# A change to a kernel

A Trainium2 kernel in raw Bass. Each change is traced through the code before it is run; then its result is given, and at the end why.

## The inputs

From the reference program:

~~~python
kernel_name = 'mk_prb_d1_jaxref_r8_664e59'
_drawn_inputs = setup_inputs
def setup_inputs(seed: int=0):
    np.random.seed(seed)
    _w = jnp.asarray
    def _L0_attn_setup():
        import jax, jax.numpy as jnp
        import numpy as np
        ALPHA = 0.99
        EMBED_DIM = 128
        SEQ_LEN = 256
        BATCH = 4
        key = jax.random.key(seed)
        k1, k2, k3 = jax.random.split(key, 3)
        x = jax.random.normal(k1, (BATCH, SEQ_LEN, EMBED_DIM), dtype=jnp.float32)
        scale = 1.0 / np.sqrt(EMBED_DIM)
        W_qkv = jax.random.uniform(k2, (3 * EMBED_DIM, EMBED_DIM), dtype=jnp.float32, minval=-scale, maxval=scale)
        b_qkv = jax.random.uniform(k3, (3 * EMBED_DIM,), dtype=jnp.float32, minval=-scale, maxval=scale)
        return {'x': x, 'W_qkv': W_qkv, 'b_qkv': b_qkv}
    _L0_attn_in = _L0_attn_setup()
    def _L0_ffn_setup():
        import jax, jax.numpy as jnp
        import numpy as np
        B, K, D = (128, 32, 128)
        E = 32
        H = int(D * 0.25)
        def _rsqrt_uniform(key, shape, d):
            bound = d ** (-0.5)
            return jax.random.uniform(key, shape, jnp.float32, -bound, bound)
        key = jax.random.key(seed)
        ks = jax.random.split(key, 7)
        return {'x': jax.random.normal(ks[0], (B, K, D), jnp.float32), 'router_w': _rsqrt_uniform(ks[1], (E, D), D), 'router_b': _rsqrt_uniform(ks[2], (E,), D), 'weights1': _rsqrt_uniform(ks[3], (E, D, H), H), 'bias1': _rsqrt_uniform(ks[4], (E, H), H), 'weights2': _rsqrt_uniform(ks[5], (E, H, D), D), 'bias2': _rsqrt_uniform(ks[6], (E, D), D)}
    _L0_ffn_in = _L0_ffn_setup()
    _d = {'L0_attn_x': _L0_attn_in['x'], 'L0_attn_W_qkv': _L0_attn_in['W_qkv'], 'L0_attn_b_qkv': _L0_attn_in['b_qkv'], 'L0_ffn_router_w': _L0_ffn_in['router_w'], 'L0_ffn_router_b': _L0_ffn_in['router_b'], 'L0_ffn_weights1': _L0_ffn_in['weights1'], 'L0_ffn_bias1': _L0_ffn_in['bias1'], 'L0_ffn_weights2': _L0_ffn_in['weights2'], 'L0_ffn_bias2': _L0_ffn_in['bias2']}
    _x0 = _d['L0_attn_x']
    _d['L0_attn_x'] = jax.random.normal(jax.random.fold_in(jax.random.key(seed), 1), (8, 256, 128), dtype=_x0.dtype)
    del _x0
    return _d
def setup_inputs(seed=0):
    import zlib
    import numpy as np
    out = dict(_drawn_inputs(seed))
    spreads = {}
    factors = {'L0_ffn_bias1': 8.0, 'L0_ffn_bias2': 3.534}
    for name, (base, spread) in spreads.items():
        noise = np.random.default_rng([zlib.crc32(name.encode()), seed]).standard_normal(out[name].shape)
        drawn = base * np.exp(spread * noise) if base else spread * noise
        out[name] = jnp.asarray(drawn.astype(out[name].dtype))
    for name, factor in factors.items():
        out[name] = (out[name] * factor).astype(out[name].dtype)
    return out
~~~

## The kernel

This version passes the check below. Lines that stand in the diff are not repeated here, as marked.

~~~python
from contextlib import ExitStack
import numpy as np
import concourse.bass as bass
from concourse import mybir
F32 = mybir.dt.float32
F32R = mybir.dt.float32r
BF16 = mybir.dt.bfloat16
ALU = mybir.AluOpType
ACT = mybir.ActivationFunctionType
AX = mybir.AxisListType
P = 128
D = 128
SEQ = 256
BATCH = 8
TOK = BATCH * SEQ
GT = 512
NG = TOK // GT
NT = GT // P
NS = GT // SEQ
E = 32
H = 32
EB = P // H
NB = E // EB
VW = D + E + 1
ALPHA = 0.99
EPS = 1e-5
WARM = 8
LEAD = 3
# ... lines 29 to 34 stand in the diff
OFF = float(2.0 ** 120)
# ... lines 36 to 42 stand in the diff
A_BK = A_BQ + 1
A_K = A_BK + 1
A_W = A_K + D
S_G = 0
S_W = S_G + D
S_U = S_W + 1
S_C = S_U + 1 + D
def shape_constants():
    c = np.zeros((P, C_W), np.float32)
    j, i = np.arange(P)[:, None], np.arange(SEQ)[None, :]
    decay = np.float32(ALPHA) ** np.maximum(i - j, 0).astype(np.float32)
    c[:, C_MASK:C_W] = np.where(i >= j, decay / np.float32(np.sqrt(D)), 0)
# ... lines 55 to 66 stand in the diff
        def ps(name, shape=(P, GT), dt=F32):
            return ctx.enter_context(nc.psum_tensor(name, list(shape), dt))
        def sem(name):
            return ctx.enter_context(nc.semaphore(name))
        const = sb("const", [P, C_W])
        ident_bf = sb("ident_bf", [P, P], BF16)
        wattn = sb("wattn", [P, A_W])
        w1 = sb("w1", [P, E * H])
        w1_hi = sb("w1_hi", [P, E * H], F32R)
        w1_lo = sb("w1_lo", [P, E * H], F32R)
        w2 = sb("w2", [P, NB * D])
        w2_hi = sb("w2_hi", [P, NB * D], F32R)
        w2_lo = sb("w2_lo", [P, NB * D], F32R)
        row_w = sb("row_w", [P, VW])
        row_b = sb("row_b", [P, VW])
        g_hi = sb("g_hi", [P, D], F32R)
        g_lo = sb("g_lo", [P, D], F32R)
        u_col = sb("u_col", [P, 1])
        bqk = sb("bqk", [P, 1])
        ones = sb("ones", [P, P])
        minus_half = sb("minus_half", [P, NT])
        warm = sb("warm", [P, 1])
        bias = sb("bias", [QE, D + H])
# ... lines 90 to 95 stand in the diff
        xT_lo = sb("xT_lo", [P, TOK], F32R)
        route = sb("route", [QE, TOK], BF16)
        x_byT = sb("x_byT", [P, TOK])
        attT = sb("attT", [P, TOK])
        outT = sb("outT", [P, TOK])
        stats = sb("stats", [P, NT, 6])
        mv = sb("mv", [P, NT, 2])
        var_eps = sb("var_eps", [P, NT])
        rstd = sb("rstd", [P, NT])
        xn = sb("xn", [P, NT, D])
        xT = sb("xT", [P, NT, P])
        v = [sb(f"v{i}", [P, NT, D]) for i in range(2)]
        v_hi = [sb(f"v_hi{i}", [P, NS, D], F32R) for i in range(2)]
        v_lo = [sb(f"v_lo{i}", [P, NS, D], F32R) for i in range(2)]
        route_rows = sb("route_rows", [P, NT, E + 1])
        keyT = sb("keyT", [P, NT, P])
        keyT_hi = sb("keyT_hi", [P, NS, P], F32R)
        keyT_lo = sb("keyT_lo", [P, NS, P], F32R)
        top = sb("top", [P, NT])
        is_top = sb("is_top", [P, NT, E])
        rank = sb("rank", [P, NT, E])
        top_rank = sb("top_rank", [P, NT])
        onehot = sb("onehot", [P, NT, Q, E], BF16)
        sc0 = sb("sc0", [P, NS, SEQ])
# ... lines 120 to 125 stand in the diff
        ps_y = ps("ps_y")
        ps_xk = ps("ps_xk")
        ps_a = ps("ps_a")
        ps_b = ps("ps_b")
# ... lines 130 to 136 stand in the diff
            sem(name) for name in ("ones_ready", "half_set", "bqk_ready", "setup_mm", "rowb_ready")]
        g_hi_ready, g_lo_ready, roww_ready, u_ready, ident_ready = [
            sem(name) for name in ("g_hi_ready", "g_lo_ready", "roww_ready", "u_ready", "ident_ready")]
        w1_hi_ready, w1_first_ready, w1_lo_ready = [
            sem(name) for name in ("w1_hi_ready", "w1_first_ready", "w1_lo_ready")]
        w2_hi_ready, w2_first_ready, w2_lo_ready = [
            sem(name) for name in ("w2_hi_ready", "w2_first_ready", "w2_lo_ready")]
        parts_ready, rest_ready, rest2_ready, gate_ready = [
            sem(name) for name in ("parts_ready", "rest_ready", "rest2_ready", "gate_ready")]
        stats_step, eps_ready, rstd_ready, xn_ready = [
            sem(name) for name in ("stats_step", "eps_ready", "rstd_ready", "xn_ready")]
        xT_mm, xT_ready, xT_hi_ready, xT_lo_ready = [
            sem(name) for name in ("xT_mm", "xT_ready", "xT_hi_ready", "xT_lo_ready")]
        rows_mm, route_rows_ready, v_ready, v_hi_ready, v_lo_ready = [
            sem(name) for name in ("rows_mm", "route_rows_ready", "v_ready", "v_hi_ready", "v_lo_ready")]
        key_mm, key_ready, key_hi_ready, key_lo_ready = [
            sem(name) for name in ("key_mm", "key_ready", "key_hi_ready", "key_lo_ready")]
        argmax_step, onehot_ready, route_mm, route_ready = [
            sem(name) for name in ("argmax_step", "onehot_ready", "route_mm", "route_ready")]
        sc_mm, sc_ready, sc_hi_ready, sc_lo_ready = [
            sem(name) for name in ("sc_mm", "sc_ready", "sc_hi_ready", "sc_lo_ready")]
        att_mm, att_ready, out_ready, half_mm, half_ready = [
# ... lines 159 to 164 stand in the diff
        def half(t, h):
            return t[:, last * GT + h * GT // 2:last * GT + (h + 1) * GT // 2]
        def last_y(h):
            return (ps_y, ps_xk)[h][:, 0:GT // 2]
        block = ctx.enter_context(nc.Block())
        @block.sync
        def _(sp):
            sp.dma_start(x[:, 0:GT], x_d[:, 0:GT]).then_inc(x0_in, 16)
            sp.dma_start(const[:, 0:C_MASK], const_d[:, 0:C_MASK]).then_inc(const_in, 16)
            sp.dma_start(w1[:], w1_d).then_inc(w1_in, 16)
            sp.dma_start(w2[:], w2_d).then_inc(w2_in, 16)
            sp.dma_start(const[:, C_MASK:], const_d[:, C_MASK:]).then_inc(mask_in, 16)
            sp.dma_start(x[:, GT:], x_d[:, GT:]).then_inc(xrest_in, 16)
            sp.dma_start(x_byT[:], xT_d).then_inc(xT_in, 16)
            for n in range(last):
                sp.wait_ge(out_ready, n + 1)
                sp.dma_start(cols(out_d, n), cols(outT, n)).then_inc(out_stored, 16)
            for h in range(2):
                sp.wait_ge(half_ready, h + 1)
                sp.dma_start(half(out_d, h), half(outT, h)).then_inc(out_stored, 16)
            sp.wait_ge(out_stored, 16 * (NG + 1))
        @block.gpsimd
        def _(pool):
# ... lines 188 to 193 stand in the diff
            def split_values(n):
                wait(pool, v_hi_ready, n + 1)
                wait(pool, att_mm, n - 1)
                pool.tensor_tensor(v_lo[n % 2][:], v[n % 2][:, 0:NT:2, :], v_hi[n % 2][:].bitcast(F32),
                                   ALU.subtract).then_inc(v_lo_ready, 1)
            def split_keys(n):
                wait(pool, key_hi_ready, n + 1)
                wait(pool, sc_mm, n)
                pool.tensor_tensor(keyT_lo[:], keyT[:, 0:NT:2, :], keyT_hi[:].bitcast(F32),
                                   ALU.subtract).then_inc(key_lo_ready, 1)
            def split_scores(n):
                wait(pool, sc_hi_ready, n + 1)
                wait(pool, att_mm, n)
                pool.tensor_tensor(sc0_lo[:], sc0[:], sc0_hi[:].bitcast(F32),
                                   ALU.subtract).then_inc(sc_lo_ready, 1)
            pool.wait_ge(half_set, 1)
            pool.wait_ge(parts_ready, 1)
            pool.tensor_tensor(bias_rest[:], bias[:], bias_parts[:], ALU.subtract).then_inc(rest_ready, 1)
            norm_scale(0)
            pool.wait_ge(parts_ready, 2)
            pool.tensor_tensor(bias_rest2[0:E, :], bias_rest[0:E, :], bias_parts[0:E, :],
                               ALU.subtract).then_inc(rest2_ready, 1)
            pool.wait_ge(w1_hi_ready, 2)
            pool.tensor_tensor(w1_lo[:, W1_FIRST:], w1[:, W1_FIRST:], w1_hi[:, W1_FIRST:].bitcast(F32),
                               ALU.subtract).then_inc(w1_lo_ready, 1)
            pool.wait_ge(w2_hi_ready, 2)
            pool.tensor_tensor(w2_lo[:, W2_FIRST:], w2[:, W2_FIRST:], w2_hi[:, W2_FIRST:].bitcast(F32),
# ... lines 221 to 230 stand in the diff
        def _(act):
# ... lines 232 to 242 stand in the diff
                act.activation(xT[:], ps_xk[:], ACT.Copy).then_inc(xT_ready, 1)
                act.activation(cols(xT_hi, n), ps_xk[:], ACT.Copy).then_inc(xT_hi_ready, 1)
            def value_hi(n):
                wait(act, v_ready, 2 * n + 2)
                wait(act, att_mm, n - 1)
                act.activation(v_hi[n % 2][:], v[n % 2][:, 0:NT:2, :], ACT.Copy).then_inc(v_hi_ready, 1)
            def evacuate_keys(n):
                wait(act, key_mm, n + 1)
                wait(act, sc_mm, n)
                wait(act, key_lo_ready, n)
                act.activation(keyT[:], ps_xk[:], ACT.Identity, bias=u_col[:]).then_inc(key_ready, 1)
                act.activation(keyT_hi[:], ps_xk[:].rearrange("p (t k) -> p t k", t=NT)[:, 0:NT:2, :],
                               ACT.Identity, bias=u_col[:]).then_inc(key_hi_ready, 1)
# ... lines 256 to 261 stand in the diff
                act.activation(sc0_hi[:], sc0[:], ACT.Copy).then_inc(sc_hi_ready, 1)
            act.wait_ge(ones_ready, 1)
            act.activation(warm[:], ones[:, 0:1], ACT.Relu)
            act.wait_ge(bias_in, 16)
            act.activation(bias_parts[:], bias[:], ACT.Copy).then_inc(parts_ready, 1)
            act.wait_ge(setup_mm, 1)
            act.activation(u_col[:], ps_att[:, S_U:S_U + 1], ACT.Copy).then_inc(u_ready, 1)
            act.activation(row_w[:, D + E:VW], ps_att[:, S_W:S_U], ACT.Copy).then_inc(roww_ready, 1)
            act.activation(row_b[:, D + E:VW], ps_att[:, S_C:S_C + 1], ACT.Copy).then_inc(rowb_ready, 1)
            act.activation(g_hi[:], ps_att[:, 0:D], ACT.Copy).then_inc(g_hi_ready, 1)
            act.wait_ge(rest_ready, 1)
            act.activation(bias_parts[0:2 * E, :], bias_rest[0:2 * E, :], ACT.Copy).then_inc(parts_ready, 1)
            act.wait_ge(w1_in, 16)
            act.activation(w1_hi[:, 0:W1_FIRST], w1[:, 0:W1_FIRST], ACT.Copy).then_inc(w1_hi_ready, 1)
            act.wait_ge(rest2_ready, 1)
            act.activation(bias_parts[0:E, :], bias_rest2[0:E, :], ACT.Copy).then_inc(parts_ready, 1)
            evacuate_x(0)
            act.activation(w1_hi[:, W1_FIRST:], w1[:, W1_FIRST:], ACT.Copy).then_inc(w1_hi_ready, 1)
            act.wait_ge(w2_in, 16)
            act.activation(w2_hi[:, 0:W2_FIRST], w2[:, 0:W2_FIRST], ACT.Copy).then_inc(w2_hi_ready, 1)
            evacuate_route(0)
            act.activation(w2_hi[:, W2_FIRST:], w2[:, W2_FIRST:], ACT.Copy).then_inc(w2_hi_ready, 1)
# ... lines 284 to 316 stand in the diff
                part.then_inc(stats_step, 1)
                wait(dve, stats_step, 2 * n + 1)
                for t in range(NT):
                    part = dve.bn_aggr(mv[:, t, :], stats[:, t, :])
                part.then_inc(stats_step, 1)
                wait(dve, stats_step, 2 * n + 2)
                wait(dve, rstd_ready, n)
                dve.tensor_scalar(var_eps[:], mv[:, :, 1], EPS, None, ALU.add).then_inc(eps_ready, 1)
            def norm_apply(n):
                wait(dve, rstd_ready, n + 1)
                wait(dve, xT_mm, n)
                for t in range(NT):
                    dve.tensor_scalar(xn[:, t, :], x[:, n * GT + t * P:n * GT + (t + 1) * P],
                                      mv[:, t, 0:1], rstd[:, t:t + 1], ALU.subtract,
                                      ALU.mult).then_inc(xn_ready, 1)
            def split_x(n):
                wait(dve, xT_hi_ready, n + 1)
                dve.tensor_tensor(cols(xT_lo, n), ps_xk[:], cols(xT_hi, n).bitcast(F32),
                                  ALU.subtract).then_inc(xT_lo_ready, 1)
            def evacuate_route_rows(n):
                wait(dve, rows_mm, n + 1)
                for k, bank in enumerate((ps_a, ps_b)):
                    dve.tensor_tensor(route_rows[:, 2 * k:2 * k + 2, :],
                                      bank[:].rearrange("p (t c) -> p t c", t=2)[:, :, D:VW],
                                      row_b[:, D:VW].unsqueeze(1).broadcast_to([P, 2, E + 1]),
                                      ALU.add).then_inc(route_rows_ready, 1)
            def evacuate_values(n):
                wait(dve, rows_mm, n + 1)
                wait(dve, att_mm, n - 1)
                wait(dve, v_lo_ready, n - 1)
                for k, bank in enumerate((ps_a, ps_b)):
                    dve.tensor_tensor(v[n % 2][:, 2 * k:2 * k + 2, :],
                                      bank[:].rearrange("p (t c) -> p t c", t=2)[:, :, 0:D],
                                      row_b[:, 0:D].unsqueeze(1).broadcast_to([P, 2, D]),
                                      ALU.add).then_inc(v_ready, 1)
            def rank_top(n):
                logits = route_rows[:, :, 0:E]
                wait(dve, route_rows_ready, 2 * n + 2)
                dve.tensor_reduce(top[:], logits, AX.X, ALU.max).then_inc(argmax_step, 1)
                wait(dve, argmax_step, 4 * n + 1)
                dve.tensor_tensor(is_top[:], logits, top[:].unsqueeze(2).broadcast_to([P, NT, E]),
                                  ALU.is_equal).then_inc(argmax_step, 1)
                wait(dve, argmax_step, 4 * n + 2)
                dve.tensor_tensor(rank[:], is_top[:],
                                  const[:, C_DESC:C_GATE].unsqueeze(1).broadcast_to([P, NT, E]),
                                  ALU.mult).then_inc(argmax_step, 1)
                wait(dve, argmax_step, 4 * n + 3)
                dve.tensor_reduce(top_rank[:], rank[:], AX.X, ALU.max).then_inc(argmax_step, 1)
                wait(dve, argmax_step, 4 * n + 4)
                wait(dve, route_mm, n)
                dve.tensor_tensor(onehot[:], rank[:].unsqueeze(2).broadcast_to([P, NT, Q, E]),
                                  top_rank[:].unsqueeze(2).unsqueeze(3).broadcast_to([P, NT, Q, E]),
                                  ALU.is_equal).then_inc(onehot_ready, 1)
            def mask_scores(n):
                wait(dve, sc_mm, n + 1)
                wait(dve, att_mm, n)
                wait(dve, sc_lo_ready, n)
                for s in range(NS):
                    dve.scalar_tensor_tensor(sc0[:, s, :], ps_a[:, s * SEQ:(s + 1) * SEQ],
                                             route_rows[:, 2 * s, E:], const[:, C_MASK:C_MASK + SEQ],
                                             ALU.add, ALU.mult)
                for s in range(NS):
                    part = dve.scalar_tensor_tensor(sc1[:, s, :], ps_b[:, s * P:(s + 1) * P],
                                                    route_rows[:, 2 * s + 1, E:], const[:, C_MASK:C_MASK + P],
                                                    ALU.add, ALU.mult)
                part.then_inc(sc_ready, 1)
            def add_attention(n):
                wait(dve, att_mm, n + 1)
                dve.tensor_tensor(cols(attT, n), ps_att[:], cols(x_byT, n), ALU.add).then_inc(att_ready, 1)
            def combine(g):
                wait(dve, att_ready, g + 1)
                wait(dve, hid_used, NB * (g + 1))
                dve.scalar_tensor_tensor(cols(outT, g), ps_y[:], 0.0, cols(attT, g), ALU.max,
                                         ALU.add).then_inc(out_ready, 1)
            def combine_half(h):
                if h == 0:
                    wait(dve, att_ready, NG)
                wait(dve, half_mm, h + 1)
                dve.scalar_tensor_tensor(half(outT, h), last_y(h), 0.0, half(attT, h), ALU.max,
                                         ALU.add).then_inc(half_ready, 1)
            dve.wait_ge(x0_in, 16)
            norm_stats(0)
            dve.wait_ge(wattn_in, 16)
# ... lines 400 to 405 stand in the diff
            dve.wait_ge(w1_hi_ready, 1)
            dve.tensor_tensor(w1_lo[:, 0:W1_FIRST], w1[:, 0:W1_FIRST], w1_hi[:, 0:W1_FIRST].bitcast(F32),
                              ALU.subtract).then_inc(w1_first_ready, 1)
            split_x(0)
            dve.wait_ge(bvr_in, 16)
            dve.wait_ge(rowb_ready, 1)
            evacuate_route_rows(0)
# ... lines 413 to 419 stand in the diff
            dve.wait_ge(w2_hi_ready, 1)
# ... lines 421 to 427 stand in the diff
            dve.wait_ge(xT_in, 16)
            for g in range(NG):
                n = g + 1
# ... lines 431 to 442 stand in the diff
                hidden_lo(g, 7)
                if g < last:
                    evacuate_values(n)
                    if n < last:
                        norm_stats(n + 1)
                add_attention(g)
                if g < last:
# ... lines 450 to 456 stand in the diff
        def _(pe):
            ident = const[:, C_ID:C_DESC]
            pieces = [slice(h * GT // 2, (h + 1) * GT // 2) for h in range(2)]
            def hidden(g, b):
# ... lines 461 to 471 stand in the diff
                pe.matmul(ps_hid[k % RP][:], gate[:, b * EB:(b + 1) * EB, :].rearrange("p e h -> p (e h)"),
                          cols(route, g), start=False, stop=True).then_inc(hid_mm, 1)
            def output(g, b):
                k = g * NB + b
                w = slice(b * D, (b + 1) * D)
                if b == 0:
# ... lines 478 to 487 stand in the diff
                k = last * NB + b
                w = slice(b * D, (b + 1) * D)
                if b == 0:
                    wait(pe, out_ready, last)
# ... lines 492 to 504 stand in the diff
                        pe.matmul(last_y(h), w2_lo[:, w], hid_hi[:, b, piece], start=False, stop=False)
                    product = pe.matmul(last_y(h), w2_hi[:, w], hid_lo[:, b, piece], start=False,
                                        stop=b == NB - 1)
                    if b == NB - 1:
                        product.then_inc(half_mm, 1)
            def transpose_x(n):
                wait(pe, key_hi_ready, n)
                for t in range(NT):
                    wait(pe, xn_ready, NT * n + t + 1)
                    part = pe.transpose(ps_xk[:, t * P:(t + 1) * P], xn[:, t, :], ident)
                part.then_inc(xT_mm, 1)
            def row_products(n):
                wait(pe, xT_ready, n + 1)
                wait(pe, sc_ready, n)
                for t in range(NT):
                    bank = (ps_a, ps_b)[t // 2]
                    part = pe.matmul(bank[:, (t % 2) * SEQ:(t % 2) * SEQ + VW], xT[:, t, :], row_w[:],
                                     start=True, stop=True)
                part.then_inc(rows_mm, 1)
            def spread_route(n):
                wait(pe, onehot_ready, n + 1)
                wait(pe, xT_lo_ready, n + 1)
                for t in range(NT):
                    part = pe.matmul(ps_xk[0:QE, t * P:(t + 1) * P],
# ... lines 529 to 536 stand in the diff
            def score_products(n):
                wait(pe, key_ready, n + 1)
                wait(pe, key_lo_ready, n + 1)
                wait(pe, route_rows_ready, 2 * n + 2)
                wait(pe, v_ready, 2 * n + 2)
                for s in range(NS):
                    xs_hi = xT_hi[:, n * GT + s * SEQ:n * GT + (s + 1) * SEQ]
                    xs_lo = xT_lo[:, n * GT + s * SEQ:n * GT + (s + 1) * SEQ]
                    acc = ps_a[:, s * SEQ:(s + 1) * SEQ]
                    pe.matmul(acc, keyT_hi[:, s, :], xs_hi, start=True, stop=False)
                    pe.matmul(acc, keyT_hi[:, s, :], xs_lo, start=False, stop=False)
                    pe.matmul(acc, keyT_lo[:, s, :], xs_hi, start=False, stop=True)
                for s in range(NS):
                    part = pe.matmul(ps_b[:, s * P:(s + 1) * P], keyT[:, 2 * s + 1, :], xT[:, 2 * s + 1, :],
                                     start=True, stop=True)
                part.then_inc(sc_mm, 1)
            def attention_products(n):
                wait(pe, sc_lo_ready, n + 1)
                wait(pe, v_lo_ready, n + 1)
                wait(pe, att_ready, n)
                for s in range(NS):
                    acc = ps_att[:, s * SEQ:(s + 1) * SEQ]
                    pe.matmul(acc, v_hi[n % 2][:, s, :], sc0_hi[:, s, :], start=True, stop=False)
                    pe.matmul(acc, v_hi[n % 2][:, s, :], sc0_lo[:, s, :], start=False, stop=False)
                    pe.matmul(acc, v_lo[n % 2][:, s, :], sc0_hi[:, s, :], start=False, stop=False)
                    part = pe.matmul(ps_att[:, s * SEQ + P:(s + 1) * SEQ], v[n % 2][:, 2 * s + 1, :], sc1[:, s, :],
                                     start=False, stop=True)
                part.then_inc(att_mm, 1)
            def keep_warm(count):
                for _ in range(count):
                    pe.matmul(ps_hid[0][:, 0:P], ones[:], ones[:], start=True, stop=True)
            pe.wait_ge(ones_ready, 1)
            keep_warm(WARM)
            pe.wait_ge(wattn_in, 16)
            wq, wk = wattn[:, A_Q:A_BQ], wattn[:, A_K:A_W]
            pe.matmul(ps_att[:, S_G:S_U], wk, wattn[:, A_Q:A_BK], start=True, stop=True)
            pe.matmul(ps_att[:, S_U:S_C], wq, wattn[:, A_BK:A_W], start=True, stop=True)
            pe.wait_ge(bqk_ready, 1)
            pe.matmul(ps_att[:, S_C:S_C + 1], ones[:], bqk[:], start=True, stop=True).then_inc(setup_mm, 1)
            keep_warm(2)
            pe.wait_ge(const_in, 16)
            transpose_x(0)
            keep_warm(1)
            pe.wait_ge(roww_ready, 1)
            pe.wait_ge(wvr_in, 16)
            row_products(0)
            pe.wait_ge(w1_first_ready, 1)
            for b in range(LEAD):
                hidden(0, b)
# ... lines 586 to 592 stand in the diff
            pe.wait_ge(w1_lo_ready, 1)
            pe.wait_ge(w2_first_ready, 1)
            pe.wait_ge(w2_lo_ready, 1)
            for g in range(NG):
                n = g + 1
                write_y = output if g < last else (lambda _, b: last_output(b))
                hidden(g, 3)
# ... lines 600 to 615 stand in the diff
                hidden(g, 7)
                hidden_gate(g, 7)
                write_y(g, 4)
                if g < last:
                    hidden(n, 0)
                attention_products(g)
                write_y(g, 5)
                if g < last:
                    spread_route(n)
# ... lines 625 to 635 stand in the diff
    import concourse.bacc as bacc
    from concourse.bass_utils import run_bass_kernel_spmd
    xs, w, b = np.asarray(L0_attn_x), np.asarray(L0_attn_W_qkv), np.asarray(L0_attn_b_qkv)
    wq, wk, wv = w[0:D], w[D:2 * D], w[2 * D:]
    biases = np.concatenate([np.asarray(L0_ffn_bias2), np.asarray(L0_ffn_bias1)], axis=1)
    data = {
        "in_x": xs.reshape(TOK // P, P, D).transpose(1, 0, 2).reshape(P, TOK),
        "in_xT": xs.reshape(TOK, D).T,
        "in_wattn": np.concatenate([wq, b[0:D, None], b[D:2 * D, None], wk], axis=1),
        "in_wvr": np.concatenate([wv.T, np.asarray(L0_ffn_router_w).T], axis=1),
        "in_bvr": np.concatenate([b[2 * D:], np.asarray(L0_ffn_router_b)]),
# ... lines 647 to 652 stand in the diff
    nc = bacc.Bacc("TRN2", target_bir_lowering=False, num_devices=1)
    aps = [nc.dram_tensor(k, v.shape, mybir.dt.from_np(v.dtype), kind="ExternalInput").ap()
           for k, v in data.items()]
    out = nc.dram_tensor("outT_d", (P, TOK), F32, kind="ExternalOutput").ap()
    build(nc, *aps, out)
    got = run_bass_kernel_spmd(nc, [data], core_ids=[0]).results[0]["outT_d"]
    return got.T.reshape(BATCH, SEQ, D)
~~~

## The check

Each version is built for the chip and then run in the instruction-level simulator with its race detector on. The run must end, and the outputs must be finite and agree with the reference within bounds. A version can fail by a data race, a semaphore race, a deadlock, NaN or inf, wrong values, a read of memory that it has not written, or a refusal by the build. The simulator fills memory that was never written with NaN and refuses most reads of bytes that still belong to an earlier tile.

## Change 1, to the kernel above

~~~diff
--- before.py
+++ after.py
@@ -29,6 +29,7 @@
 RP = 3
 RH = NB
 Q = 3
+APART = (2, 4, 5, 6)
 QE = Q * E
 W1_FIRST = LEAD * P
 W2_FIRST = NB // 2 * D
@@ -36,7 +37,9 @@
 C_ID = 0
 C_DESC = C_ID + P
 C_GATE = C_DESC + E
-C_MASK = C_GATE + E
+C_EXPERT = C_GATE + E
+C_RANK = C_EXPERT + NB
+C_MASK = C_RANK + 1
 C_W = C_MASK + SEQ
 A_Q = 0
 A_BQ = A_Q + D
@@ -55,12 +58,18 @@
     c[:, C_ID:C_DESC] = np.eye(P)
     c[:, C_DESC:C_GATE] = E - np.arange(E)
     own = np.arange(P)[:, None] % E == np.arange(E)[None, :]
-    c[:, C_GATE:C_MASK] = np.where(own, OFF, -OFF)
+    c[:, C_GATE:C_EXPERT] = np.where(own, OFF, -OFF)
+    c[:, C_EXPERT:C_RANK] = E - (EB * np.arange(NB)[None, :] + np.arange(P)[:, None] // H)
+    c[:, C_RANK] = E - np.arange(P) % E
     return c
 def wait(eng, sem, value):
     if value > 0:
         eng.wait_ge(sem, value)
-def build(nc, x_d, xT_d, wattn_d, wvr_d, bvr_d, w1_d, w2_d, b_d, const_d, out_d):
+def apart(k):
+    return k // NB * len(APART) + sum(b < k % NB for b in APART)
+def together(k):
+    return k - apart(k)
+def build(nc, x_d, xT_d, wattn_d, wvr_d, bvr_d, w1_d, w2_d, b_d, b1_d, const_d, out_d):
     with ExitStack() as ctx:
         def sb(name, shape, dt=F32):
             return ctx.enter_context(nc.sbuf_tensor(name, shape, dt))
@@ -90,6 +99,8 @@
         bias_rest = sb("bias_rest", [QE, D + H])
         bias_rest2 = sb("bias_rest2", [QE, D + H])
         bias_parts = sb("bias_parts", [QE, D + H], BF16)
+        b1_col = sb("b1_col", [P, NB])
+        spread = sb("spread", [E, P], BF16)
         gate = sb("gate", [QE, E, H], BF16)
         x = sb("x", [P, TOK])
         xT_hi = sb("xT_hi", [P, TOK], F32R)
@@ -120,6 +131,9 @@
         sc0_hi = sb("sc0_hi", [P, NS, SEQ], F32R)
         sc0_lo = sb("sc0_lo", [P, NS, SEQ], F32R)
         sc1 = sb("sc1", [P, NS, P])
+        index = sb("index", [P, TOK], BF16)
+        hid = sb("hid", [P, 2, GT])
+        routed = sb("routed", [P, 2, GT])
         hid_hi = sb("hid_hi", [P, RH, GT], F32R)
         hid_lo = sb("hid_lo", [P, RH, GT], F32R)
         ps_hid = [ps(f"ps_hid{i}") for i in range(RP)]
@@ -130,7 +144,7 @@
         ps_att = ps("ps_att")
         x0_in, xrest_in, xT_in = [sem(name) for name in ("x0_in", "xrest_in", "xT_in")]
         wattn_in, wvr_in, bvr_in = [sem(name) for name in ("wattn_in", "wvr_in", "bvr_in")]
-        w1_in, w2_in, bias_in = [sem(name) for name in ("w1_in", "w2_in", "bias_in")]
+        w1_in, w2_in, bias_in, b1_in = [sem(name) for name in ("w1_in", "w2_in", "bias_in", "b1_in")]
         const_in, mask_in = [sem(name) for name in ("const_in", "mask_in")]
         out_stored = sem("out_stored")
         ones_ready, half_set, bqk_ready, setup_mm, rowb_ready = [
@@ -159,6 +173,10 @@
             sem(name) for name in ("att_mm", "att_ready", "out_ready", "half_mm", "half_ready")]
         hid_mm, hid_hi_ready, hid_lo_ready, hid_used = [
             sem(name) for name in ("hid_mm", "hid_hi_ready", "hid_lo_ready", "hid_used")]
+        apart_mm, hid_ready, routed_ready, apart_hi_ready, apart_lo_ready = [
+            sem(name) for name in ("apart_mm", "hid_ready", "routed_ready", "apart_hi_ready", "apart_lo_ready")]
+        spread_ready, index_mm, index_ready = [
+            sem(name) for name in ("spread_ready", "index_mm", "index_ready")]
         last = NG - 1
         def cols(t, n):
             return t[:, bass.ts(n, GT)]
@@ -188,6 +206,13 @@
             pool.memset(ones[:], 1.0).then_inc(ones_ready, 1)
             pool.memset(minus_half[:], -0.5).then_inc(half_set, 1)
             pool.dma_start(row_b[:, 0:D + E], bvr_d.partition_broadcast(P)).then_inc(bvr_in, 16)
+            def hidden_lo_apart(g, b):
+                k = g * NB + b
+                m = apart(k)
+                wait(pool, apart_hi_ready, m + 1)
+                wait(pool, hid_used, k + 1 - RH)
+                pool.tensor_tensor(hid_lo[:, b, :], routed[:, m % 2, :], hid_hi[:, b, :].bitcast(F32),
+                                   ALU.subtract).then_inc(apart_lo_ready, 1)
             def norm_scale(n):
                 wait(pool, eps_ready, n + 1)
                 pool.tensor_tensor(rstd[:], var_eps[:], minus_half[:], ALU.pow).then_inc(rstd_ready, 1)
@@ -221,10 +246,14 @@
                                ALU.subtract).then_inc(w2_lo_ready, 1)
             split_values(0)
             for g in range(NG):
+                if g < last:
+                    norm_scale(g + 1)
+                hidden_lo_apart(g, 2)
                 split_keys(g)
-                if g < last:
-                    norm_scale(g + 1)
+                hidden_lo_apart(g, 4)
+                hidden_lo_apart(g, 5)
                 split_scores(g)
+                hidden_lo_apart(g, 6)
                 if g < last:
                     split_values(g + 1)
         @block.scalar
@@ -232,11 +261,25 @@
             act.dma_start(wattn[:], wattn_d).then_inc(wattn_in, 16)
             act.dma_start(bias[:], b_d).then_inc(bias_in, 16)
             act.dma_start(row_w[:, 0:D + E], wvr_d).then_inc(wvr_in, 16)
+            act.dma_start(b1_col[:], b1_d).then_inc(b1_in, 16)
             def hidden_hi(g, b):
                 k = g * NB + b
-                wait(act, hid_mm, k + 1)
+                wait(act, hid_mm, together(k + 1))
                 wait(act, hid_used, k + 1 - RH)
                 act.activation(hid_hi[:, b, :], ps_hid[k % RP][:], ACT.Relu).then_inc(hid_hi_ready, 1)
+            def hidden_apart(g, b):
+                k = g * NB + b
+                m = apart(k)
+                wait(act, apart_mm, m + 1)
+                wait(act, routed_ready, m - 1)
+                act.activation(hid[:, m % 2, :], ps_hid[k % RP][:], ACT.Relu,
+                               bias=b1_col[:, b:b + 1]).then_inc(hid_ready, 1)
+            def hidden_hi_apart(g, b):
+                k = g * NB + b
+                m = apart(k)
+                wait(act, routed_ready, m + 1)
+                wait(act, hid_used, k + 1 - RH)
+                act.activation(hid_hi[:, b, :], routed[:, m % 2, :], ACT.Copy).then_inc(apart_hi_ready, 1)
             def evacuate_x(n):
                 wait(act, xT_mm, n + 1)
                 wait(act, sc_mm, n)
@@ -256,6 +299,9 @@
             def evacuate_route(n):
                 wait(act, route_mm, n + 1)
                 act.activation(cols(route, n), ps_xk[0:QE, :], ACT.Copy).then_inc(route_ready, 1)
+            def evacuate_index(n):
+                wait(act, index_mm, n + 1)
+                act.activation(cols(index, n), ps_xk[:], ACT.Copy).then_inc(index_ready, 1)
             def scores_hi(n):
                 wait(act, sc_ready, n + 1)
                 wait(act, att_mm, n)
@@ -284,33 +330,47 @@
             hidden_hi(0, 0)
             value_hi(0)
             act.wait_ge(u_ready, 1)
+            act.wait_ge(b1_in, 16)
             for g in range(NG):
                 n = g + 1
                 if g == 0:
+                    evacuate_index(g)
                     hidden_hi(g, 1)
-                    hidden_hi(g, 2)
+                    hidden_apart(g, 2)
+                hidden_hi(g, 3)
+                hidden_hi_apart(g, 2)
                 evacuate_keys(g)
-                hidden_hi(g, 3)
-                hidden_hi(g, 4)
+                hidden_apart(g, 4)
                 if g < last:
                     evacuate_x(n)
-                hidden_hi(g, 5)
+                hidden_apart(g, 5)
+                hidden_hi_apart(g, 4)
                 scores_hi(g)
-                hidden_hi(g, 6)
+                hidden_apart(g, 6)
+                hidden_hi_apart(g, 5)
                 hidden_hi(g, 7)
+                hidden_hi_apart(g, 6)
                 if g < last:
                     evacuate_route(n)
                     hidden_hi(n, 0)
+                    evacuate_index(n)
+                    hidden_hi(n, 1)
                     value_hi(n)
-                    hidden_hi(n, 1)
-                    hidden_hi(n, 2)
+                    hidden_apart(n, 2)
         @block.vector
         def _(dve):
             def hidden_lo(g, b):
                 k = g * NB + b
-                wait(dve, hid_hi_ready, k + 1)
+                wait(dve, hid_hi_ready, together(k + 1))
                 dve.scalar_tensor_tensor(hid_lo[:, b, :], ps_hid[k % RP][:], 0.0, hid_hi[:, b, :].bitcast(F32),
                                          ALU.max, ALU.subtract).then_inc(hid_lo_ready, 1)
+            def mask(g, b):
+                m = apart(g * NB + b)
+                wait(dve, index_ready, g + 1)
+                wait(dve, hid_ready, m + 1)
+                wait(dve, apart_lo_ready, m - 1)
+                dve.scalar_tensor_tensor(routed[:, m % 2, :], cols(index, g), const[:, C_EXPERT + b:C_EXPERT + b + 1],
+                                         hid[:, m % 2, :], ALU.is_equal, ALU.mult).then_inc(routed_ready, 1)
             def norm_stats(n):
                 for t in range(NT):
                     part = dve.bn_stats(stats[:, t, :], x[:, n * GT + t * P:n * GT + (t + 1) * P])
@@ -400,6 +460,7 @@
             dve.tensor_tensor(bqk[:], wattn[:, A_BQ:A_BK], wattn[:, A_BK:A_K], ALU.mult).then_inc(bqk_ready, 1)
             dve.wait_ge(const_in, 16)
             dve.tensor_copy(ident_bf[:], const[:, C_ID:C_DESC]).then_inc(ident_ready, 1)
+            dve.tensor_copy(spread[:], const[0:E, C_RANK:C_MASK].broadcast_to([E, P])).then_inc(spread_ready, 1)
             norm_apply(0)
             dve.wait_ge(g_hi_ready, 1)
             dve.tensor_tensor(g_lo[:], ps_att[:, 0:D], g_hi[:].bitcast(F32), ALU.subtract).then_inc(g_lo_ready, 1)
@@ -413,7 +474,7 @@
             rank_top(0)
             dve.wait_ge(parts_ready, 3)
             dve.tensor_tensor(gate[:], bias_parts[:, D:].unsqueeze(1).broadcast_to([QE, E, H]),
-                              const[0:QE, C_GATE:C_MASK].unsqueeze(2).broadcast_to([QE, E, H]),
+                              const[0:QE, C_GATE:C_EXPERT].unsqueeze(2).broadcast_to([QE, E, H]),
                               ALU.min).then_inc(gate_ready, 1)
             evacuate_values(0)
             hidden_lo(0, 0)
@@ -421,7 +482,7 @@
             dve.tensor_tensor(w2_lo[:, 0:W2_FIRST], w2[:, 0:W2_FIRST], w2_hi[:, 0:W2_FIRST].bitcast(F32),
                               ALU.subtract).then_inc(w2_first_ready, 1)
             hidden_lo(0, 1)
-            hidden_lo(0, 2)
+            mask(0, 2)
             dve.wait_ge(xrest_in, 16)
             norm_stats(1)
             dve.wait_ge(mask_in, 16)
@@ -431,12 +492,12 @@
                 if g < last:
                     norm_apply(n)
                 hidden_lo(g, 3)
-                hidden_lo(g, 4)
+                mask(g, 4)
                 mask_scores(g)
-                hidden_lo(g, 5)
+                mask(g, 5)
                 if g < last:
                     split_x(n)
-                hidden_lo(g, 6)
+                mask(g, 6)
                 if g < last:
                     evacuate_route_rows(n)
                     rank_top(n)
@@ -450,7 +511,7 @@
                     hidden_lo(n, 0)
                     hidden_lo(n, 1)
                     combine(g)
-                    hidden_lo(n, 2)
+                    mask(n, 2)
             combine_half(0)
             combine_half(1)
         @block.tensor
@@ -461,11 +522,17 @@
                 k = g * NB + b
                 w = slice(b * P, (b + 1) * P)
                 acc = ps_hid[k % RP][:]
-                wait(pe, hid_lo_ready, k + 1 - RP)
+                done = b in APART
+                if k >= RP and (b - RP) % NB in APART:
+                    wait(pe, hid_ready, apart(k + 1 - RP))
+                else:
+                    wait(pe, hid_lo_ready, together(k + 1 - RP))
                 wait(pe, xT_lo_ready, g + 1)
                 pe.matmul(acc, w1_hi[:, w], cols(xT_hi, g), start=True, stop=False)
                 pe.matmul(acc, w1_hi[:, w], cols(xT_lo, g), start=False, stop=False)
-                pe.matmul(acc, w1_lo[:, w], cols(xT_hi, g), start=False, stop=False)
+                product = pe.matmul(acc, w1_lo[:, w], cols(xT_hi, g), start=False, stop=done)
+                if done:
+                    product.then_inc(apart_mm, 1)
             def hidden_gate(g, b):
                 k = g * NB + b
                 wait(pe, route_ready, g + 1)
@@ -478,10 +545,16 @@
                     wait(pe, out_ready, g)
                     wait(pe, route_ready, g + 1)
                     pe.matmul(ps_y[:], bias_parts[:, 0:D], cols(route, g), start=True, stop=False)
-                wait(pe, hid_hi_ready, k + 1)
+                if b in APART:
+                    wait(pe, apart_hi_ready, apart(k + 1))
+                else:
+                    wait(pe, hid_hi_ready, together(k + 1))
                 pe.matmul(ps_y[:], w2_hi[:, w], hid_hi[:, b, :], start=False, stop=False)
                 pe.matmul(ps_y[:], w2_lo[:, w], hid_hi[:, b, :], start=False, stop=False)
-                wait(pe, hid_lo_ready, k + 1)
+                if b in APART:
+                    wait(pe, apart_lo_ready, apart(k + 1))
+                else:
+                    wait(pe, hid_lo_ready, together(k + 1))
                 pe.matmul(ps_y[:], w2_hi[:, w], hid_lo[:, b, :], start=False,
                           stop=b == NB - 1).then_inc(hid_used, 1)
             def last_output(b):
@@ -492,13 +565,19 @@
                     wait(pe, key_hi_ready, NG)
                     for h in range(2):
                         pe.matmul(last_y(h), bias_parts[:, 0:D], half(route, h), start=True, stop=False)
-                wait(pe, hid_hi_ready, k + 1)
+                if b in APART:
+                    wait(pe, apart_hi_ready, apart(k + 1))
+                else:
+                    wait(pe, hid_hi_ready, together(k + 1))
                 if b < NB - 1:
                     for h, piece in enumerate(pieces):
                         pe.matmul(last_y(h), w2_hi[:, w], hid_hi[:, b, piece], start=False, stop=False)
                     for h, piece in enumerate(pieces):
                         pe.matmul(last_y(h), w2_lo[:, w], hid_hi[:, b, piece], start=False, stop=False)
-                wait(pe, hid_lo_ready, k + 1)
+                if b in APART:
+                    wait(pe, apart_lo_ready, apart(k + 1))
+                else:
+                    wait(pe, hid_lo_ready, together(k + 1))
                 for h, piece in enumerate(pieces):
                     if b == NB - 1:
                         pe.matmul(last_y(h), w2_hi[:, w], hid_hi[:, b, piece], start=False, stop=False)
@@ -529,8 +608,12 @@
                                      onehot[:, t].rearrange("p q e -> p (q e)"), ident_bf[:],
                                      start=True, stop=True)
                 part.then_inc(route_mm, 1)
+            def spread_index(n):
+                wait(pe, spread_ready, 1)
+                wait(pe, route_ready, n + 1)
+                pe.matmul(ps_xk[:], spread[:], route[0:E, n * GT:(n + 1) * GT], start=True, stop=True).then_inc(index_mm, 1)
             def key_products(n):
-                wait(pe, route_ready, n + 1)
+                wait(pe, index_ready, n + 1)
                 pe.matmul(ps_xk[:], g_hi[:], cols(xT_hi, n), start=True, stop=False)
                 pe.matmul(ps_xk[:], g_hi[:], cols(xT_lo, n), start=False, stop=False)
                 pe.matmul(ps_xk[:], g_lo[:], cols(xT_hi, n), start=False, stop=True).then_inc(key_mm, 1)
@@ -586,7 +669,8 @@
             pe.wait_ge(ident_ready, 1)
             spread_route(0)
             pe.wait_ge(gate_ready, 1)
-            for b in range(LEAD):
+            spread_index(0)
+            for b in (0, 1):
                 hidden_gate(0, b)
             pe.wait_ge(g_lo_ready, 1)
             key_products(0)
@@ -600,16 +684,13 @@
                 hidden_gate(g, 3)
                 write_y(g, 0)
                 hidden(g, 4)
-                hidden_gate(g, 4)
                 write_y(g, 1)
                 if g < last:
                     transpose_x(n)
                 score_products(g)
                 hidden(g, 5)
-                hidden_gate(g, 5)
                 write_y(g, 2)
                 hidden(g, 6)
-                hidden_gate(g, 6)
                 if g < last:
                     row_products(n)
                 write_y(g, 3)
@@ -625,11 +706,11 @@
                     hidden(n, 1)
                     hidden_gate(n, 0)
                     hidden_gate(n, 1)
+                    spread_index(n)
                 write_y(g, 6)
                 write_y(g, 7)
                 if g < last:
                     hidden(n, 2)
-                    hidden_gate(n, 2)
                     key_products(n)
 def kernel(L0_attn_x, L0_attn_W_qkv, L0_attn_b_qkv, L0_ffn_router_w, L0_ffn_router_b,
            L0_ffn_weights1, L0_ffn_bias1, L0_ffn_weights2, L0_ffn_bias2):
@@ -647,6 +728,7 @@
         "in_w1": np.asarray(L0_ffn_weights1).transpose(1, 0, 2).reshape(D, E * H),
         "in_w2": np.asarray(L0_ffn_weights2).reshape(NB, P, D).transpose(1, 0, 2).reshape(P, NB * D),
         "in_b": np.concatenate([biases] * Q),
+        "in_b1": np.asarray(L0_ffn_bias1).reshape(NB, P).T,
         "in_const": shape_constants(),
     }
     data = {k: np.ascontiguousarray(v) for k, v in data.items()}
~~~

### Trace

1. The hunks in order.
 - Constants: `APART = (2, 4, 5, 6)`; `const` gains `C_EXPERT` (8 columns) and `C_RANK` (1 column).
 - Helpers `apart(k)` and `together(k)`; `build` takes `b1_d`.
 - New SBUF: `b1_col`, `spread` (BF16), `index` (BF16), `hid` and `routed` (two slots each). New semaphores: `b1_in`, `apart_mm`, `hid_ready`, `routed_ready`, `apart_hi_ready`, `apart_lo_ready`, `spread_ready`, `index_mm`, `index_ready`.
 - Pool: `hidden_lo_apart`; `norm_scale(g + 1)` moves to the front of the loop.
 - ACT: a `b1_col` DMA, `hidden_apart`, `hidden_hi_apart`, `evacuate_index`, a new order.
 - DVE: `mask`, a copy into `spread`, `gate` reads `C_GATE:C_EXPERT`.
 - PE: `hidden` ends the group for apart blocks, four `hidden_gate` calls per group go, `spread_index` writes `ps_xk`, and the waits in `output`, `last_output` and `key_products` change.
 - Host: `in_b1`.

2. Counting helpers. `apart(8) = 4`, `together(8) = 4`. For k=11 (g=1, b=3), `apart(12) = 4 + 1 = 5`, so `together(12) = 7`. `hid_mm` rises only in `hidden_gate`: blocks 0, 1, 3, 7 of group 0, then 0, 1, 3 of group 1, which is 7. The last block, k=31, needs 16, equal to 4 × 4. Negative arguments: `together(-2)` is -2 - (-4 + 3) = -1, `together(-1)` is -1 and `together(0)` is 0, so `wait` skips all three. The counts agree.

3. Reuse of `ps_hid`. Is the old reader of a bank always named? In `hidden`, `(b - RP) % NB` gives 5, 6, 7, 0, 1, 2, 3, 4 for b=0..7. So b=0, 1, 5, 7 wait on `hid_ready`, the rest on `hid_lo_ready`. k=5 waits `hid_ready` ≥ `apart(3)` = 1 (block 2). k=7 waits `apart(5)` = 2 (block 4). k=9 waits `apart(7)` = 4 (block 6). k=10 waits `together(8)` = 4 (block 7). An apart block's only PSUM reader is `hidden_apart`, which carries `hid_ready`. A together block's ACT read precedes the DVE read through `hid_hi_ready`. No bank is shared between two engines at once.

4. The two-slot buffers. `hidden_apart` m writes `hid[m % 2]` after `routed_ready` ≥ m-1, so `mask` m-2 has finished. `mask` m writes `routed[m % 2]` after `apart_lo_ready` ≥ m-1; Pool's subtraction m-2 had waited `apart_hi_ready` ≥ m-1, so the ACT read of that slot is also over. With m=4: values 3 and 3 cover m=2 and earlier. Closed.

5. `hid_hi` and `hid_lo` slots. `hidden_hi_apart` and `hidden_lo_apart` both wait `hid_used` ≥ k+1-8, the PE's last read of that slot. PE reads of an apart slot wait `apart_hi_ready` and `apart_lo_ready` at `apart(k + 1)`: k=2 gives 1, k=4 gives 2, k=12 gives 6. Each semaphore is raised by one engine in block order. In the last group `k + 1 - RH` reaches 24 at most, which the first three groups' `output` calls supply.

6. `ps_xk` gains a tenant. Sequence for a group: transpose, ACT and DVE evacuations, `spread_route`, `evacuate_route`, `spread_index`, `evacuate_index`, `key_products`. `spread_index` waits `route_ready` n+1; `key_products` waits `index_ready` n+1; `evacuate_index` waits `index_mm` n+1. `spread_route` still waits `xT_lo_ready`, and `transpose_x` still waits `key_hi_ready`. The last group's `last_y(1)` is `ps_xk` too, and `key_hi_ready` ≥ NG comes after the fourth index evacuation. Closed.

7. Does `hidden_apart` or `mask` use anything not yet loaded? `b1_in` is waited by ACT before the loop, and every `hidden_apart` is in the loop. `C_EXPERT` and `C_RANK` lie below `C_MASK`, inside the first `const` DMA; DVE waits `const_in` before `spread`. `spread_ready` guards the matmul. `mask` waits `index_ready` g+1.

8. Values. `spread[e, p]` is 32 - e for e < 32. `route[0:E]` is one copy of the one-hot, so every partition of `ps_xk` gets 32 - e for the chosen expert. Integers to 32 are exact in bf16. `C_EXPERT + b` holds 32 - (4b + p//32), the expert of row p in block b, so `is_equal` selects the same rows as the ±`OFF` gate did. `in_b1` is `(E, H)` reshaped to `(8, 128)` and transposed, so row p of column b is expert 4b + p//32, unit p%32. relu(acc + bias) times 0 or 1 equals the old result. The dict order (`in_b`, `in_b1`, `in_const`) matches `build`.

9. Legality. `mask` has SBUF inputs at partition 0 and a [P, 1] fp32 scalar; the Trainium skill ("VectorE: DVE Perf Modes") says a scalar operand is read per partition at its own dtype. Inputs of different dtypes, bf16 and fp32, are converted on load into an fp32 ALU. `hidden_lo_apart` touches SBUF only, as GpSimd must. `spread_index` pairs two bf16 operands over 32 partitions and writes 512 fp32 columns, one bank. SBUF grows by 4096 × 3 + 256 + 32 + 36 bytes; the visible tensors total roughly 160 to 175 KiB, well below the limit of about 208 KiB.

10. Deadlock, prologue. PE `spread_index(0)` needs `gate_ready` (DVE, after `rank_top(0)`) and `route_ready` 1 (ACT, before `hidden_hi(0, 0)`). ACT `hidden_hi(0, 0)` needs `hid_mm` 1, which follows `spread_index(0)`; that matmul needs no index evacuation, so no cycle. ACT then does `value_hi(0)` and `evacuate_index(0)`, which lets `key_products(0)` go. `hidden_hi(0, 1)` and `hidden_apart(0, 2)` have their producers already issued on PE. DVE `mask(0, 2)` follows.

11. Deadlock, g=0. PE `hidden(0, 3)` needs `hid_lo_ready` 1. ACT `hidden_hi(0, 3)`, then `hidden_hi_apart(0, 2)` (`routed_ready` 1), then keys. Pool does `norm_scale(1)` first, which DVE `norm_apply(1)` needs before `hidden_lo(0, 3)`; had the keys stayed first, Pool's apart subtraction would not matter to it either. PE `hidden(0, 4)` frees ACT `hidden_apart(0, 4)`, DVE `mask(0, 4)`. ACT `evacuate_x(1)` needs `sc_mm` 1, which needs `key_lo_ready` 1: Pool `split_keys(0)` follows `hidden_lo_apart(0, 2)`, already fed. PE `hidden(0, 6)` needs `hid_lo_ready` 3, DVE block 3. DVE `mask(0, 6)` needs `apart_lo_ready` 2, Pool's block 4, fed by `hidden_hi_apart(0, 4)` before `scores_hi(0)`. Pool `hidden_lo_apart(0, 5)` before `split_scores(0)` needs `apart_hi_ready` 3, issued after `hidden_apart(0, 6)`; that needs PE `hidden(0, 6)`, which is ahead of `attention_products(0)`. No cycle.

12. Turn to g=1. PE order: `hidden(1, 0)`, attention, y5, `spread_route(1)`, `hidden(1, 1)`, gates, `spread_index(1)`, y6, y7, `hidden(1, 2)`, keys. ACT order: route, `hidden_hi(1, 0)`, index, `hidden_hi(1, 1)`, `value_hi(1)`, `hidden_apart(1, 2)`. `hid_used` 1 and 2 are long past. `combine(0)` needs `hid_used` 8, which needs Pool's block 6, fed by `hidden_hi_apart(0, 6)` before the route evacuation. `mask(1, 2)` comes after `combine(0)` and PE reaches `hidden(1, 2)` without it. `norm_scale(2)` follows `split_values(1)`, fed by `value_hi(1)`, ahead of DVE's `norm_apply(2)`. The last group drops only its `n` work, and the remaining chain is that of step 11.

13. Weighing. Counts, slots, values and orders all close. The riskiest new access is `spread_index` overwriting `ps_xk` between route and keys, closed by `wait(pe, route_ready, n + 1)` and `wait(pe, index_ready, n + 1)`. Remaining doubt lies in builder checks on the mixed-dtype `mask`. The forecast is a pass.

Verdict before the run: it passes the check (chance of passing: 88 in 100).

### Result

The version passed the check.

## Why change 1 passed

A near version failed with a data race:

~~~text
PsumBankConflict: PSUM bank conflict (core 0): PE WRITE(ps_hid0) and the earlier Activation READ(ps_hid0) both use PSUM bank 0, partitions 0-31, and nothing orders them: the earlier instruction is Activation instruction #20 and engine PE is only synchronized with Activation instructions through #18.
Prior Instruction I-199 : ACT Activation wait:S[hid_mm]>=1 out=[dt.float32r@hid_hi_set:[[4096, 128], [1, 512]]] in=[dt.float32@ps_hid0_set:[[512, 128], [1, 512]], 0, 1, 0] func=ActivationFunctionType.Relu  update:S[hid_hi_ready]++1
[cut]
~~~

From that version to this one:

~~~diff
--- before.py
+++ after.py
@@ -174,6 +174,6 @@
         hid_mm, hid_hi_ready, hid_lo_ready, hid_used = [
             sem(name) for name in ("hid_mm", "hid_hi_ready", "hid_lo_ready", "hid_used")]
-        hid_ready, routed_ready, apart_hi_ready, apart_lo_ready = [
-            sem(name) for name in ("hid_ready", "routed_ready", "apart_hi_ready", "apart_lo_ready")]
+        apart_mm, hid_ready, routed_ready, apart_hi_ready, apart_lo_ready = [
+            sem(name) for name in ("apart_mm", "hid_ready", "routed_ready", "apart_hi_ready", "apart_lo_ready")]
         spread_ready, index_mm, index_ready = [
             sem(name) for name in ("spread_ready", "index_mm", "index_ready")]
@@ -265,5 +265,5 @@
             def hidden_hi(g, b):
                 k = g * NB + b
-                wait(act, hid_mm, k + 1)
+                wait(act, hid_mm, together(k + 1))
                 wait(act, hid_used, k + 1 - RH)
                 act.activation(hid_hi[:, b, :], ps_hid[k % RP][:], ACT.Relu).then_inc(hid_hi_ready, 1)
@@ -271,5 +271,5 @@
                 k = g * NB + b
                 m = apart(k)
-                wait(act, hid_mm, k + 1)
+                wait(act, apart_mm, m + 1)
                 wait(act, routed_ready, m - 1)
                 act.activation(hid[:, m % 2, :], ps_hid[k % RP][:], ACT.Relu,
@@ -533,5 +533,5 @@
                 product = pe.matmul(acc, w1_lo[:, w], cols(xT_hi, g), start=False, stop=done)
                 if done:
-                    product.then_inc(hid_mm, 1)
+                    product.then_inc(apart_mm, 1)
             def hidden_gate(g, b):
                 k = g * NB + b
~~~

The easiest place to break is the PE-to-ACT handoff over `ps_hid`. Blocks 2, 4, 5 and 6 now finish at the third product in `hidden`, while the others finish in `hidden_gate`. In the prologue PE issues `hidden(0, 0)`, `hidden(0, 1)` and `hidden(0, 2)` before `hidden_gate(0, 0)`, so completions do not come in block order.

Two counters keep this right. `product.then_inc(apart_mm, 1)` is met by `wait(act, apart_mm, m + 1)`, and `hid_mm`, raised only by gate matmuls, by `wait(act, hid_mm, together(k + 1))`. Within each counter the increments follow block order: 0, 1, 3, 7 and 2, 4, 5, 6.

The near version raised `hid_mm` in both places and waited for `k + 1`. Block 2's product made it 1, so the ACT read waiting for `hid_mm` at 1 could start on `ps_hid0` before block 0's gate matmul. The message names that read (I-199) and a PE write of `ps_hid0`. The write is likely `hidden_gate(0, 0)`, since the cut message does not identify it.

The deciding rule comes from the code: a count of `k + 1` stands for each block k only if increments arrive in block order. That unordered PE and ACT accesses to one bank are a fault comes from the message and from the Trainium skill's page on PSUM.

The trace in hindsight. The forecast was right. Step 2 decided it, with "`hid_mm` rises only in `hidden_gate`" and the matching counts. No step checks the `apart_mm` wait, and step 13 names `spread_index` as the riskiest access, not the handoff that the near version broke.

Step 9 is false: "roughly 160 to 175 KiB"; the visible tensors total about 156 KiB. Step 12 is false: "The last group drops only its `n` work"; it also replaces `output` with `last_output` and `combine` with `combine_half`.

The order on each engine that steps 10 to 12 use is printed, in the kernel and in the diff. The pass settles the open doubt about the mixed-dtype `mask` for the build and simulator only; on a chip it is not run.

To carry over. When a change moves the finishing matmul of some blocks to an earlier point in PE's order, list the semaphore's increments in issue order and check that every wait value still names its own block. Where the orders differ, as here, check that each kind of block has its own counter, or that the wait values follow the issue order.
